# A change to a kernel

A Trainium2 kernel in raw Bass. Each change is traced through the code before it is run; then its result is given, and at the end why.

## The inputs

From the reference program:

~~~python
kernel_name = 'mk_conv_preact_d2_conv_nchw256_r4_c5e8cd'
~~~

The reference program's inputs, by name, type and shape:

~~~text
x: float32 [32, 64, 28, 28]
L0_conv_w1: float32 [256, 64, 3, 3]
L0_conv_bn1_scale: float32 [256]
L0_conv_bn1_bias: float32 [256]
L0_conv_bn1_mean: float32 [256]
L0_conv_bn1_var: float32 [256]
L0_conv_w2: float32 [256, 64, 3, 3]
L0_conv_bn2_scale: float32 [256]
L0_conv_bn2_bias: float32 [256]
L0_conv_bn2_mean: float32 [256]
L0_conv_bn2_var: float32 [256]
L0_conv_lambdas: float32 [4]
L1_conv_masks: float32 [8, 128, 128]
L1_conv_conv_w: float32 [1, 3, 7, 7]
L1_conv_in_gamma: float32 [64]
L1_conv_in_beta: float32 [64]
~~~

## The kernel

This version passes the check below. Parts that the changes do not touch are left out, as marked.

~~~python
from contextlib import ExitStack
import numpy as np
import concourse.bass as bass
from concourse import mybir
ALU = mybir.AluOpType
ACT = mybir.ActivationFunctionType
AX_X = mybir.AxisListType.X
F32 = mybir.dt.float32
BF16 = mybir.dt.bfloat16
F16 = mybir.dt.float16
P = 128
B, C, H, W = 32, 64, 28, 28
# ... lines 13 to 18 stand in the diff
PAD = (H + 2) * PW
KS = 9
CH = 4
CP = CH * W
NJ = H // CH
MB, MH, MW = 8, 128, 128
KW = 7
NCH = 3
EPS = 1e-5
ROUND = 1.5 * 2.0 ** 23
IMG = 2046.0
GATE = 1024.0
BASE = 1324.0
MID = 144.0 / GATE
REACH = 600.0
# ... lines 34 to 42 stand in the diff
K_RW = K_SEL + 64
K_N = K_RW + CH * CP
Q_SCALE, Q_BIAS, Q_MEAN, Q_VAR, Q_LAM, Q_GAMMA, Q_BETA, Q_N = 0, 4, 8, 12, 16, 18, 19, 20
CLEARED = 5
BIG = 1024
LOW = 512 - HALF
AT_GROUP = 496
AT_ATT = 392
def wait(eng, sem, count):
    if count > 0:
        eng.wait_ge(sem, count)
def has(t):
    return 0 <= t < NT
def build(nc, x, w1, w2, par, scale1, masks, band_w, cst, out):
# ... lines 57 to 62 left out
    with ctx:
        def sb(name, shape, dt):
            return ctx.enter_context(nc.sbuf_tensor(name, shape, dt))
        def sem(name):
            return ctx.enter_context(nc.semaphore(name))
        X = sb("X", [P, NT, HW], F32)
        o = sb("o", [P, NT, HW], F32)
        signs = sb("signs", [P, HW], F16)
        E = sb("E", [P, 2, PAD], F16)
        round1 = sb("round1", [P, HW], F32)
        first = sb("first", [P, 2, HW], F16)
        round2 = sb("round2", [P, 2, HW], F16)
        gate0 = sb("gate0", [P, 2, HW], F16)
        S2 = sb("S2", [P, 2, 2, PAD], F16)
# ... lines 77 to 103 left out
        w2t = sb("w2t", [P, 9, 2 * 64], F16)
        wa = sb("wa", [P, 2, 2, 3, 64], BF16)
        join_w = sb("join_w", [P, P], F16)
        half_w = sb("half_w", [P, P], F16)
        cs = sb("cs", [P, K_N], F32)
        band = sb("band", [CP, NCH * 3 * CH, W], F32)
        prm = sb("prm", [P, Q_N], F32)
# ... lines 111 to 113 left out
        shf = sb("shf", [P, 4], F32)
# ... lines 115 to 118 left out
        thr = sb("thr", [P, 2], F32)
        flip_row = sb("flip_row", [P, P], F16)
        flip_col = sb("flip_col", [P, 2], F32)
# ... lines 122 to 125 left out
        kap = sb("kap", [P, 2], F32)
        kaps = sb("kaps", [P, 1], F32)
        beta = sb("beta", [P, 1], F32)
# ... lines 129 to 131 left out
        warm = sb("warm", [P, HALF], F16)
        idle = sb("idle", [P, 4], F32)
        mh = sb("mh", [MW, MB, H], F32)
        mhw = sb("mhw", [CP, MB + 2, NJ], F32)
        mlo = sb("mlo", [CP, MB, NJ], F32)
        mT = sb("mT", [CP, B, NJ], F32)
        mR = sb("mR", [CP, 2, CP], F32)
        def late(t, n, rows=P):
            return o[0:rows, :, :].rearrange("p t n -> p (t n)")[:, t * HW:t * HW + n]
# ... lines 141 to 147 stand in the diff
        big = [ctx.enter_context(nc.psum_tensor(f"big{i}", [P, BIG], F32)) for i in range(3)]
        small = [ctx.enter_context(nc.psum_tensor(f"small{i}", [P, 512], F32)) for i in range(2)]
        SLOT = {"c2_0": 0, "c1_1": 0, "c1_0": 1, "y": 1, "c2_1": 2, "join": 2}
# ... lines 151 to 166 stand in the diff
            sem(n) for n in ("w2_signs", "w2_sums", "w2_flips", "w2_ready", "col_read"))
        cleared, prep, prep_pow, bn1_ready = sem("cleared"), sem("prep"), sem("prep_pow"), sem("bn1_ready")
        parts_ready, mix_ready, beta_ready, beta_sum = (
            sem(n) for n in ("parts_ready", "mix_ready", "beta_ready", "beta_sum"))
        mask_h, mask_hs, mask_hw, mask_mix, mask_turned, mask_rows = (
            sem(n) for n in ("mask_h", "mask_hs", "mask_hw", "mask_mix", "mask_turned", "mask_rows"))
        mask_stored, half_ready, mix_prep = sem("mask_stored"), sem("half_ready"), sem("mix_prep")
        stats = [sem(f"stats{i}") for i in range(3)]
        local = [sem(f"local{i}") for i in range(3)]
        group1, group2 = sem("group1"), sem("group2")
        mean1, mean2 = sem("mean1"), sem("mean2")
        steps1, steps2 = sem("steps1"), sem("steps2")
        var1, var2 = sem("var1"), sem("var2")
        rstd1, rstd2, shift2 = sem("rstd1"), sem("rstd2"), sem("shift2")
        bias1, shift1, square1 = sem("bias1"), sem("shift1"), sem("square1")
        signed, joined, packed = sem("signed"), sem("joined"), sem("packed")
        conv1_done, rounded1, whole1, parted1 = sem("conv1_done"), sem("rounded1"), sem("whole1"), sem("parted1")
        gated0, gated = sem("gated0"), sem("gated")
        conv2_done, rounded2, whole2, split = sem("conv2_done"), sem("rounded2"), sem("whole2"), sem("split")
# ... lines 186 to 207 left out
        def _(sp):
# ... lines 209 to 218 left out
            def store_attention(t):
                if has(t) and t % 2:
                    sp.wait_ge(sigm, t // 2 + 1)
                    sp.dma_start(a_group[t // 2], att_s[:, :]).then_inc(att_stored, 16)
            def load_attention(t):
                if not has(t):
                    return
                sp.wait_ge(att_stored, (t // 2 + 1) * 16)
                wait(sp, o_ready, t - 1)
                for i in range(2):
                    sp.dma_start(att_b[64 * i:64 * i + 64, t % 2, :],
                                 a_dram[t * 2 + i].partition_broadcast(64)).then_inc(att_bc[t % 2], 16)
            def store_out(t):
                if not has(t):
                    return
                if t < POOL_SUMS:
                    sp.wait_ge(fin_added, t + 1)
                else:
# ... lines 237 to 246 stand in the diff
            load_x(3)
            sp.dma_start(band[:, :, :], band_w).then_inc(band_in, 16)
            for t in range(4, NT):
                load_x(t)
            for g in range(2):
                sp.wait_ge(mask_rows, g + 1)
                sp.dma_start(m_dram.rearrange("(g b) (j n) -> g (b j) n", g=2, n=CP)[g], mR[:, g, :])\
                  .then_inc(mask_stored, 16)
            sp.wait_ge(mask_stored, 32)
# ... lines 256 to 268 left out
            sp.wait_ge(stored, NT * 16)
        @block.gpsimd
        def _(pool):
            def clear_borders():
                flat = S2[:, :, :, :].rearrange("p a q n -> p (a q) n")
                inside = flat[:, :, 2 * PW - 1:2 * PW + 1]
                sides = bass.AP(inside.tensor, inside.offset, [list(inside.ap[0]), list(inside.ap[1]),
                                                               [PW, H - 1], [1, 2]])
                pool.memset(flat[:, :, 0:PW + 1], 0.0).then_inc(cleared, 1)
# ... lines 278 to 296 stand in the diff
                then(pool.tensor_tensor(rest[:, 0, :], alpha_s[:, :], part[:, 0, :], ALU.subtract))
# ... lines 298 to 303 stand in the diff
                    for r in range(2):
                        for n in range(3):
                            pool.tensor_scalar(wa[:, i, r, n, :], cs[:, K_SEL:K_SEL + 64], part[:, n, r:r + 1],
                                               -2.0 * GATE if i else 2.0, ALU.mult, ALU.mult).then_inc(mix_ready, 1)
            def power1(n):
                a, z = BATCHES[n]
                pool.wait_ge(var1, n + 1)
                pool.tensor_tensor(r1[:, a:z], ve1[:, a:z], mhalf[:, 0:z - a], ALU.pow).then_inc(rstd1, 1)
            def make_bias1(n):
                a, z = BATCHES[n]
                pool.wait_ge(beta_ready, 1)
                pool.wait_ge(rstd1, n + 1)
                pool.tensor_tensor(nmr1[:, a:z], nm1[:, a:z], r1[:, a:z], ALU.mult).then_inc(shift1, 1)
                pool.wait_ge(shift1, n + 1)
                pool.tensor_scalar(b1[:, a:z], nmr1[:, a:z], beta[:, :], None, ALU.add).then_inc(bias1, 1)
# ... lines 319 to 345 left out
            def scale3(t):
# ... lines 347 to 354 left out
                pool.tensor_tensor(nsc3[:, one], r3[:, one], ng5[:, :], ALU.mult).then_inc(nscale3, 1)
                pool.wait_ge(nscale3, t + 1)
                pool.tensor_scalar(bi3[:, one], mv[:, 2, t, 0:1], nsc3[:, one], g5[:, 1:2], ALU.mult, ALU.add)\
                    .then_inc(scale3_ready, 1)
                pool.tensor_scalar(sc3[:, one], nsc3[:, one], -1.0, None, ALU.mult).then_inc(scale3_ready, 1)
            def last_sum(t):
                if has(t):
                    pool.wait_ge(fin_relu, t + 1)
                    pool.tensor_tensor(o[:, t, :], o[:, t, :], X[:, t, :], ALU.add).then_inc(fin_added, 1)
            pool.memset(mhalf[:, :], -0.5).then_inc(half_ready, 1)
            pool.memset(E[:, :, :], 0.0).then_inc(cleared, 1)
            pool.wait_ge(half_ready, 1)
            pool.wait_ge(prep, 1)
# ... lines 368 to 381 stand in the diff
                last_sum(k - 7)
                scale3(k - 6)
                if k in BATCH_STEP:
                    power1(BATCH_STEP[k])
                    make_bias1(BATCH_STEP[k])
                power2(k - 1)
# ... lines 388 to 405 left out
        def _(act):
            def sign_x(t):
                if not has(t):
                    return
                act.wait_ge(mean1, batch(t) + 1)
                wait(act, joined, t)
                act.activation(signs[:, :], X[:, t, :], ACT.Sign, bias=nm1[:, t:t + 1]).then_inc(signed, 1)
            def pack_signs(t):
                if not has(t):
                    return
                if t == 0:
# ... lines 417 to 432 stand in the diff
                    return
                act.wait_ge(conv2_done, t * 2 + hh + 1)
                wait(act, whole2, t * 2 + hh - 1)
                wait(act, split, t * 2 + hh - 1)
                act.activation(round2[:, hh, :], sums(f"c2_{hh}"), ACT.Copy, bias=BASE - MID).then_inc(rounded2, 1)
            def move_back(t, hh):
                if not has(t):
                    return
                act.wait_ge(rounded2, t * 2 + hh + 1)
                wait(act, y_done, (t - 2) * 2 + hh + 1)
                act.activation(RD[:, t % 2, hh, 0, :], round2[:, hh, :], ACT.Copy, bias=-BASE).then_inc(whole2, 1)
# ... lines 444 to 449 left out
            def normalise2(t):
                if has(t):
                    act.wait_ge(shift2, t + 1)
                    act.activation(o[:, t, :], X[:, t, :], ACT.Identity, bias=nmr2[:, t:t + 1],
                                   scale=r2[:, t:t + 1]).then_inc(norm2, 1)
            def sigmoid(t):
                if has(t) and t % 2:
                    act.wait_ge(att_done, t // 2 + 1)
                    wait(act, att_stored, t // 2 * 16)
                    act.activation(att_s[:, :], small[0][0:4 * NJ, AT_ATT:AT_ATT + CP], ACT.Sigmoid).then_inc(sigm, 1)
            def repeat_picks():
                act.wait_ge(cst_rest, 16)
                act.activation(picks[:, :, :], cs[0:4 * NJ, K_ID:K_ID + 4 * NJ].unsqueeze(2)
                               .to_broadcast([4 * NJ, 4 * NJ, 64]), ACT.Copy).then_inc(picks_ready, 1)
            def last_relu(t):
                if has(t):
                    act.wait_ge(scale3_ready, 2 * t + 2)
                    act.activation(o[:, t, :], o[:, t, :], ACT.Relu, bias=bi3[:, t:t + 1],
                                   scale=sc3[:, t:t + 1]).then_inc(fin_relu, 1)
            def sign_w1(q):
                act.wait_ge(w1_in[q], 16)
# ... lines 471 to 491 stand in the diff
                move_back(k, 0)
                if has(k + 1):
                    round_sums1(k + 1, 0)
                sigmoid(k - 3)
                round_sums2(k, 1)
                move_back(k, 1)
                if has(k + 1):
                    round_sums1(k + 1, 1)
                sign_x(k + 2)
# ... lines 501 to 515 left out
        def _(dve):
# ... lines 517 to 521 left out
            def stats_x(t):
                if has(t):
                    dve.wait_ge(x_in[t], 16)
                    stats_of(t, 0, X[:, t, :])
# ... lines 526 to 536 left out
            def group_terms(n, a, z, nm, ve, mean, chain, count, var):
                ps = group_at(n, z - a).rearrange("p (t m) -> p m t", m=2)
                dve.tensor_scalar(nm[:, a:z], ps[:, 0, :], -1.0, None, ALU.mult).then_inc(mean, 1)
                dve.tensor_scalar(veps[:, n, a:z], ps[:, 1, :], EPS, None, ALU.add).then_inc(chain, 1)
                dve.tensor_tensor(dm[:, n, a:z], mv[:, n, a:z, 0], ps[:, 0, :], ALU.subtract).then_inc(chain, 1)
                dve.wait_ge(chain, 2 * count)
                if z - a == 1:
                    dve.scalar_tensor_tensor(ve[:, a:z], dm[:, n, a:z], dm[:, n, a:z], veps[:, n, a:z],
                                             ALU.mult, ALU.add).then_inc(var, 1)
                    return
                dve.tensor_tensor(dm2[:, a:z], dm[:, n, a:z], dm[:, n, a:z], ALU.mult).then_inc(square1, 1)
                dve.wait_ge(square1, count - 2)
                dve.tensor_tensor(ve[:, a:z], dm2[:, a:z], veps[:, n, a:z], ALU.add).then_inc(var, 1)
            def terms1(n):
                dve.wait_ge(group1, n + 1)
                group_terms(0, *BATCHES[n], nm1, ve1, mean1, steps1, n + 1, var1)
            def terms2(t):
                if has(t):
# ... lines 555 to 571 stand in the diff
                    wait(dve, y_done, (t - 2) * 2 + hh + 1)
                    dve.scalar_tensor_tensor(RD[:, t % 2, hh, 1, :], round2[:, hh, :], BASE, sums(f"c2_{hh}"),
                                             ALU.subtract, ALU.subtract).then_inc(split, 1)
            def finish_block(t):
                if has(t):
                    dve.wait_ge(y_done, 2 * t + 2)
                    dve.wait_ge(rstd1, batch(t) + 1)
                    wait(dve, x1_ready, t - 1)
                    dve.scalar_tensor_tensor(acc0[:, t % 2, :], X[:, t, :], r1[:, t:t + 1], sums("y"),
                                             ALU.mult, ALU.add).then_inc(y_added, 1)
            def add_x(t):
                dve.wait_ge(block_relu, t + 1)
                dve.wait_ge(x1_ready, t)
                dve.tensor_tensor(X[:, t, :], X[:, t, :], acc0[:, t % 2, :], ALU.add).then_inc(x1_ready, 1)
# ... lines 586 to 590 left out
            def reduce_chunks(t, n):
# ... lines 592 to 596 left out
                ps = small[1 - n % 2][0:CP, 0:nj * (P + 2)].rearrange("p (j m) -> p j m", m=P + 2)
                dst = [red[:, t // 2 % 2, c, 1 + j0:1 + j0 + nj, 2 * (t % 2):2 * (t % 2) + 2] for c in range(2)]
# ... lines 599 to 601 left out
            def attend_last(t):
                dve.wait_ge(att_spread, t - POOL_ATTENDS + 1)
                dve.tensor_tensor(o[:, t, :], o[:, t, :], big[t % 2][:, LOW:LOW + HW], ALU.mult).then_inc(o_last, 1)
            def last_sum(t):
                dve.wait_ge(fin_relu, t + 1)
                dve.tensor_tensor(o[:, t, :], o[:, t, :], X[:, t, :], ALU.add).then_inc(fin_last, 1)
            n_prep = [0]
            def link(ins):
                n_prep[0] += 1
                ins.then_inc(prep, 1)
                dve.wait_ge(prep, n_prep[0])
            def scales():
                dve.wait_ge(prep_pow, 1)
                link(dve.tensor_tensor(inv[:, :], prm[:, Q_SCALE:Q_SCALE + 4], rs[:, :], ALU.mult))
# ... lines 616 to 628 stand in the diff
                link(dve.tensor_scalar(at_near[:, :], at_near[:, :], 0.0, None, ALU.is_gt))
                link(dve.scalar_tensor_tensor(thr[:, :], near[:, :], 0.5, at_near[:, :], ALU.add, ALU.subtract))
            def sign_weights(q):
                dve.wait_ge(scale_sign, 1)
                dve.wait_ge(w1_signs, q + 1)
# ... lines 634 to 682 stand in the diff
            dve.memset(half_w[64:P, 64:P], 1.0).then_inc(half_ones, 1)
            dve.wait_ge(par_in, 16)
            dve.tensor_scalar(pv[:, :], prm[:, Q_VAR:Q_VAR + 4], EPS, None, ALU.add).then_inc(prep, 1)
            n_prep[0] += 1
            stats_x(0)
            scales()
# ... lines 689 to 728 stand in the diff
                    stats_x(t)
            stats_o(10)
            add_x(15)
            stats_x1(15)
            reduce_chunks(14, 0)
            terms2(15)
# ... lines 735 to 748 left out
        def _(pe):
            def group_1(n):
                a, z = BATCHES[n]
                pe.wait_ge(local[0], z)
                wait(pe, var1, n)
                if n >= 3:
                    wait(pe, pooled, 3 * (a - 4))
                pe.matmul(group_at(0, z - a), cs[:, K_PAIR:K_PAIR + P],
                          mv[:, 0, a:z, :].rearrange("p t m -> p (t m)"), start=True, stop=True).then_inc(group1, 1)
            def group_2(t):
                if not has(t):
                    return
                pe.wait_ge(local[1], t + 1)
                wait(pe, pooled, 3 * t - 4)
                wait(pe, sigm, (t - 1) // 2)
                pe.matmul(group_at(1), cs[:, K_PAIR:K_PAIR + P], mv[:, 1, t, :], start=True, stop=True)\
                  .then_inc(group2, 1)
            def join(t):
# ... lines 767 to 775 stand in the diff
                at = (row0 + dy) * PW + dx
                return bass.AP(src.tensor, src.offset + at, [list(src.ap[0]), [PW, RH], [1, W]])
            def conv1(t, q):
# ... lines 779 to 787 stand in the diff
                                       w1t[64 * hh:64 * hh + 64, q, s, :],
                                       window(RH * hh, s // 3, s % 3, E[64 * hh:64 * hh + 64, t % 2, :]),
# ... lines 790 to 800 stand in the diff
                                           w2t[64 * r:64 * r + 64, s, 64 * q:64 * q + 64],
                                           window(RH * hh, s // 3, s % 3, S2[64 * r:64 * r + 64, t % 2, q, :]),
                                           start=(s == 0), stop=(s == 8))
                mm.then_inc(conv2_done, 1)
            def mix(t, hh):
                if not has(t):
                    return
                pe.wait_ge(split, 2 * t + hh + 1)
                if has(t + 1):
                    pe.wait_ge(gated, 2 * t + 3)
                pe.wait_ge(whole2, 2 * t + hh + 1)
                if t == 0 and hh == 0:
                    pe.wait_ge(mix_ready, 12)
                at = LOW + HALF * hh
                for m in range(6):
                    r, n = m // 3, m % 3
                    for i in range(2):
                        mm = pe.matmul(big[SLOT["y"]][64 * i:64 * i + 64, at:at + HALF], wa[:, i, r, n, :],
# ... lines 819 to 821 left out
            def turn(t, n):
# ... lines 823 to 833 left out
                for j in range(3 * n, min(3 * n + 3, NJ)):
                    at = (j - 3 * n) * (P + 2)
                    mm = pe.matmul(small[1 - n % 2][0:CP, at:at + P + 2], o[:, t, CP * j:CP * (j + 1)],
                                   cs[:, K_ID:K_ID + P + 2], start=True, stop=True)
                mm.then_inc(turned, 1)
            def attention(t):
# ... lines 840 to 845 left out
                for m in range(9):
                    c, dj = m // 3, m % 3
                    mm = pe.matmul(small[0][0:4 * NJ, AT_ATT:AT_ATT + CP],
# ... lines 849 to 852 left out
            def keep_clock(n, bank):
                for _ in range(n):
                    pe.matmul(bank[:, LOW:512], warm[:, 0:P], warm[:, :], start=True, stop=True)
            def spread_attention(t):
# ... lines 857 to 860 left out
                for at in range(0, HW, CP):
                    row = at // CP * 4 + 2 * (t % 2)
                    for a, b in ((at, min(at + CP, HALF)), (max(at, HALF), at + CP)):
                        if a < b:
                            mm = pe.matmul(big[t % 2][:, LOW + a:LOW + b],
                                           picks[:, row:row + 2, :].rearrange("p r c -> p (r c)"),
                                           att_s[:, a - at:b - at], start=True, stop=True)
# ... lines 868 to 874 stand in the diff
                mm.then_inc(mask_h, 1)
            def resize_mask_w():
                pe.wait_ge(mask_hs, 1)
                pe.wait_ge(cst_rest, 16)
                pe.wait_ge(var1, 3)
                for k in range(CH):
                    mm = pe.matmul(small[1][0:CP, 0:MB * NJ], cs[:, K_RW + CP * k:K_RW + CP * (k + 1)],
# ... lines 882 to 888 stand in the diff
                                   mT[:, 16 * g:16 * g + 16, :].rearrange("p b j -> p (b j)"),
                                   cs[0:CP, K_ID:K_ID + CP], start=True, stop=True)
                mm.then_inc(mask_turned, 1)
# ... lines 892 to 902 stand in the diff
                                       start=(s == 0), stop=(s == 8))
                mm.then_inc(w2_sums, 1)
# ... lines 905 to 933 stand in the diff
                    group_1(BATCH_STEP[k])
# ... lines 935 to 956 stand in the diff
            attention(13)
            for n in range(3):
                turn(14, n)
            pe.wait_ge(split, 2 * NT)
            keep_clock(8, big[2])
            group_2(15)
            keep_clock(10, big[2])
            for n in range(3):
                turn(15, n)
            keep_clock(3, big[2])
            attention(15)
            keep_clock(2, big[2])
            for t in range(POOL_ATTENDS, NT):
                spread_attention(t)
def resize_weights(n_in, n_out):
# ... lines 972 to 974 left out
    at = (np.arange(n_out, dtype=f) + f(0.5)) * inv - f(0.5)
    w = np.maximum(f(0), f(1) - np.abs(at[None, :] - np.arange(n_in, dtype=f)[:, None]) / kernel)
    return (w / w.sum(axis=0, keepdims=True)).astype(f)
def constants():
    cst = np.zeros((P, K_N), np.float32)
# ... lines 980 to 991 left out
def kernel(x, L0_conv_w1, L0_conv_bn1_scale, L0_conv_bn1_bias, L0_conv_bn1_mean, L0_conv_bn1_var, L0_conv_w2,
# ... lines 993 to 998 left out
    w2 = np.asarray(L0_conv_w2).reshape(2, 2, 64, C, 9)
    w2_l = np.ascontiguousarray(w2.transpose(1, 3, 4, 0, 2)).reshape(P, 2 * 9 * 64)
    prm = np.zeros((P, Q_N), np.float32)
    for at, one, two in ((Q_SCALE, L0_conv_bn1_scale, L0_conv_bn2_scale), (Q_BIAS, L0_conv_bn1_bias, L0_conv_bn2_bias),
                         (Q_MEAN, L0_conv_bn1_mean, L0_conv_bn2_mean), (Q_VAR, L0_conv_bn1_var, L0_conv_bn2_var)):
# ... lines 1004 to 1006 left out
    prm[:, Q_GAMMA] = np.tile(np.asarray(L1_conv_in_gamma), 2)
    prm[:, Q_BETA] = np.tile(np.asarray(L1_conv_in_beta), 2)
# ... lines 1009 to 1031 left out
~~~

## The check

Each version is built for the chip and then run in the instruction-level simulator with its race detector on. The run must end, and the outputs must be finite and agree with the reference within bounds. A version can fail by a data race, a semaphore race, a deadlock, NaN or inf, wrong values, a read of memory that it has not written, or a refusal by the build. The simulator fills memory that was never written with NaN and refuses most reads of bytes that still belong to an earlier tile.

## Change 1, to the kernel above

~~~diff
--- before.py
+++ after.py
@@ -13,6 +13,7 @@
 HW = H * W
 HALF = HW // 2
 RH = H // 2
+TOP = RH + 1
 NT = B // 2
 G = 4
 PW = W + 2
@@ -34,9 +35,9 @@
 SELECTED = 5.0
 K_PAIR = 0
 K_JOIN = K_PAIR + P
-K_RH = K_JOIN + P
-K_FIRST = K_RH + H
-K_ID = K_FIRST
+K_FIRST = K_JOIN + P
+K_RH = K_FIRST
+K_ID = K_RH + H
 K_MEAN = K_ID + P
 K_FOLD = K_MEAN + 2
 K_SEL = K_FOLD + P
@@ -141,7 +142,9 @@
         w1f = late(4, 2 * KS * P).rearrange("p (q n) -> p q n", q=2)
         w2f = late(7, 2 * 9 * 64)
         mfull = late(9, MB * MW, MH).rearrange("p (b w) -> p b w", w=MW)
-        scale_f = late(15, 2 * P)
+        scale_row = sb("scale_row", [1, 2 * P], F32)
+        row_s = sb("row_s", [1, 2 * P], F16)
+        ones_row = sb("ones_row", [1, P], F16)
         w1s = sb("w1s", [P, 2, KS, P], F16)
         scale_s = sb("scale_s", [P, 2 * P], F16)
         w2s = sb("w2s", [P, 9, 2 * 64], F16)
@@ -151,16 +154,20 @@
         def sums(name, first_half=0, halves=2):
             at = LOW + HALF * first_half
             return big[SLOT[name]][:, at:at + halves * HALF]
-        def inside(padded):
-            at = padded[:, PW + 1:PW + 1 + (H - 1) * PW + W]
-            return bass.AP(at.tensor, at.offset, [list(at.ap[0]), [PW, H], [1, W]])
+        def c1(t, q):
+            return "c2_1" if t == 0 and q == 1 else f"c1_{q}"
+        def inside(padded, row=0, rows=H):
+            at = padded[:, PW + 1 + row * PW:PW + 1 + (row + rows - 1) * PW + W]
+            return bass.AP(at.tensor, at.offset, [list(at.ap[0]), [PW, rows], [1, W]])
         def group_at(n, t=1):
             return small[1 - n][:, AT_GROUP:AT_GROUP + 2 * t]
         x_in = [sem(f"x_in{t}") for t in range(NT)]
         w1_in = [sem(f"w1_in{q}") for q in range(2)]
         w2_in, par_in, cst_in, mask_in, band_in = (
             sem(n) for n in ("w2_in", "par_in", "cst_in", "mask_in", "band_in"))
-        cst_rest, scale_in, half_ones = sem("cst_rest"), sem("scale_in"), sem("half_ones")
+        cst_rest, row_in, half_ones = sem("cst_rest"), sem("row_in"), sem("half_ones")
+        row_signed, row_spread, ones_ready = sem("row_signed"), sem("row_spread"), sem("ones_ready")
+        top1, parted_top, gated_top = sem("top1"), sem("parted_top"), sem("gated_top")
         w1_signs, w1_ready, join_ready = sem("w1_signs"), sem("w1_ready"), sem("join_ready")
         scale_sign = sem("scale_sign")
         w2_signs, w2_sums, w2_flips, w2_ready, col_read = (
@@ -237,10 +244,11 @@
                     sp.wait_ge(fin_last, t - POOL_SUMS + 1)
                 sp.dma_start(out_v[t], o[:, t, :]).then_inc(stored, 16)
             load_x(0)
+            sp.dma_start(cs[:, 0:K_FIRST], cst[:, 0:K_FIRST]).then_inc(cst_in, 16)
             for q in range(2):
                 sp.dma_start(w1f[:, q, :], w1[:, q, :]).then_inc(w1_in[q], 16)
+            sp.dma_start(w2f, w2).then_inc(w2_in, 16)
             load_x(1)
-            sp.dma_start(w2f, w2).then_inc(w2_in, 16)
             sp.dma_start(cs[:, K_FIRST:K_N], cst[:, K_FIRST:K_N]).then_inc(cst_rest, 16)
             sp.dma_start(mfull, masks.rearrange("b h w -> h b w")).then_inc(mask_in, 16)
             load_x(2)
@@ -278,19 +286,27 @@
                 pool.memset(flat[:, :, PAD - PW - 1:PAD], 0.0).then_inc(cleared, 1)
                 pool.memset(sides, 0.0).then_inc(cleared, 1)
                 pool.memset(red[:, :, :, :, :], 0.0).then_inc(cleared, 1)
-            def mix_scales():
-                steps = [0]
-                def then(ins):
-                    steps[0] += 1
-                    ins.then_inc(mix_prep, 1)
-                    pool.wait_ge(mix_prep, steps[0])
+            n_mix = [0]
+            def then(ins):
+                n_mix[0] += 1
+                ins.then_inc(mix_prep, 1)
+                pool.wait_ge(mix_prep, n_mix[0])
+            def fold_scales():
                 pool.wait_ge(par_in, 16)
                 pool.wait_ge(bn1_ready, 1)
+                then(pool.tensor_tensor(kap[:, :], shf[:, 2:4], prm[:, Q_LAM:Q_LAM + 2], ALU.mult))
+                pool.tensor_tensor(kaps[:, :], kap[:, 0:1], kap[:, 1:2], ALU.add).then_inc(beta_sum, 1)
                 then(pool.tensor_tensor(alpha[:, :], inv[:, 2:4], prm[:, Q_LAM:Q_LAM + 2], ALU.mult))
                 then(pool.tensor_scalar(ng5[:, :], prm[:, Q_GAMMA:Q_GAMMA + 1], -SELECTED, None, ALU.mult))
                 then(pool.tensor_scalar(g5[:, :], prm[:, Q_GAMMA:Q_GAMMA + 2], SELECTED, None, ALU.mult))
-                then(pool.tensor_tensor(kap[:, :], shf[:, 2:4], prm[:, Q_LAM:Q_LAM + 2], ALU.mult))
-                pool.tensor_tensor(kaps[:, :], kap[:, 0:1], kap[:, 1:2], ALU.add).then_inc(beta_sum, 1)
+            def flip_weights():
+                pool.wait_ge(w2_signs, 1)
+                pool.wait_ge(w2_flips, 2)
+                for a, z in ((0, 5), (5, 9)):
+                    pool.tensor_tensor(w2t[:, a:z, :], w2s[:, a:z, :],
+                                       flip_row[:, :].unsqueeze(1).to_broadcast([P, z - a, P]), ALU.mult)\
+                        .then_inc(w2_ready, 1)
+            def mix_parts():
                 pool.wait_ge(col_read, 1)
                 then(pool.tensor_tensor(alpha_s[:, :], alpha[:, :], flip_col[:, :], ALU.mult))
                 then(pool.tensor_copy(part[:, 0, :], alpha_s[:, :]))
@@ -298,6 +314,22 @@
                 then(pool.tensor_copy(part[:, 1, :], rest[:, 0, :]))
                 then(pool.tensor_tensor(rest[:, 1, :], rest[:, 0, :], part[:, 1, :], ALU.subtract))
                 then(pool.tensor_copy(part[:, 2, :], rest[:, 1, :]))
+            def mix_masks():
+                pool.wait_ge(mask_hs, 4)
+                n_r = B // MB
+                m_v = mT[:, :, :].rearrange("p (b r) j -> p b r j", r=n_r)
+                for r in range(n_r):
+                    at = (r + 0.5) / n_r - 0.5
+                    lo = 0 if at < 0 else 1
+                    hi_w = at + 1 if at < 0 else at
+                    pool.tensor_scalar(mlo[:, :, :], mhw[:, lo:lo + MB, :], 1.0 - hi_w, None, ALU.mult)\
+                        .then_inc(mask_mix, 1)
+                    pool.wait_ge(mask_mix, 3 * r + 1)
+                    pool.tensor_scalar(m_v[:, :, r, :], mhw[:, lo + 1:lo + 1 + MB, :], hi_w, None, ALU.mult)\
+                        .then_inc(mask_mix, 1)
+                    pool.wait_ge(mask_mix, 3 * r + 2)
+                    pool.tensor_tensor(m_v[:, :, r, :], m_v[:, :, r, :], mlo[:, :, :], ALU.add).then_inc(mask_mix, 1)
+                    pool.wait_ge(mask_mix, 3 * r + 3)
             def mix_weights():
                 pool.wait_ge(cst_rest, 16)
                 for i in range(2):
@@ -368,14 +400,17 @@
             pool.tensor_tensor(rs[:, :], pv[:, :], mhalf[:, 0:4], ALU.pow).then_inc(prep_pow, 1)
             power1(0)
             clear_borders()
+            fold_scales()
+            flip_weights()
             power1(1)
-            mix_scales()
+            mix_parts()
             mix_weights()
+            make_bias1(0)
+            mix_masks()
+            make_bias1(1)
             power1(2)
-            for n in range(3):
-                make_bias1(n)
+            make_bias1(2)
             pool.wait_ge(cleared, CLEARED)
-            pool.wait_ge(mask_mix, 8)
             for k in range(1, NT):
                 attend(k - 5)
                 add_x(k - 1)
@@ -417,16 +452,28 @@
                     act.wait_ge(cleared, 1)
                 act.wait_ge(joined, t + 1)
                 wait(act, conv1_done, t * 2 - 2)
+                if t == 1:
+                    for hh in range(2):
+                        p = act.activation(inside(E[:, t % 2, :], RH * hh, RH),
+                                           small[hh][:, 0:HALF].rearrange("p (h w) -> p h w", w=W), ACT.Copy)
+                    p.then_inc(packed, 1)
+                    return
                 act.activation(inside(E[:, t % 2, :]), sums("join").rearrange("p (h w) -> p h w", w=W), ACT.Copy)\
                    .then_inc(packed, 1)
             def round_sums1(t, q):
                 act.wait_ge(conv1_done, t * 2 + q + 1)
                 wait(act, whole1, t * 2 + q)
-                act.activation(round1[:, :], sums(f"c1_{q}"), ACT.Copy, bias=ROUND, scale=1.0 / IMG)\
+                act.activation(round1[:, :], sums(c1(t, q)), ACT.Copy, bias=ROUND, scale=1.0 / IMG)\
                    .then_inc(rounded1, 1)
                 act.wait_ge(rounded1, t * 2 + q + 1)
                 wait(act, parted1, t * 2 + q - 1)
                 wait(act, gated0, t * 2 + q - 1)
+                if t == 0:
+                    act.activation(first[:, q, 0:TOP * W], round1[:, 0:TOP * W], ACT.Copy, bias=-ROUND)\
+                       .then_inc(top1, 1)
+                    act.activation(first[:, q, TOP * W:HW], round1[:, TOP * W:HW], ACT.Copy, bias=-ROUND)\
+                       .then_inc(whole1, 1)
+                    return
                 act.activation(first[:, q, :], round1[:, :], ACT.Copy, bias=-ROUND).then_inc(whole1, 1)
             def round_sums2(t, hh):
                 if not has(t):
@@ -471,21 +518,22 @@
                 act.activation(w1s[:, q, :, :].rearrange("p s o -> p (s o)"), w1f[:, q, :], ACT.Sign)\
                    .then_inc(w1_signs, 1)
             act.dma_start(prm[:, :], par).then_inc(par_in, 16)
-            act.dma_start(cs[:, 0:K_FIRST], cst[:, 0:K_FIRST]).then_inc(cst_in, 16)
-            act.dma_start(scale_f, scale1.partition_broadcast(P)).then_inc(scale_in, 16)
+            act.dma_start(scale_row[:, :], scale1.unsqueeze(0)).then_inc(row_in, 16)
             act.wait_ge(half_ready, 1)
             act.activation(idle[:, :], mhalf[:, 0:4], ACT.Sign)
-            act.wait_ge(scale_in, 16)
-            act.activation(scale_s[:, :], scale_f, ACT.Sign).then_inc(scale_sign, 1)
+            act.wait_ge(row_in, 16)
+            act.activation(row_s[:, :], scale_row[:, :], ACT.Sign).then_inc(row_signed, 1)
+            act.wait_ge(row_spread, 1)
+            act.activation(scale_s[:, :], small[0][:, 0:2 * P], ACT.Copy).then_inc(scale_sign, 1)
             sign_x(0)
             sign_w1(0)
             pack_signs(0)
             sign_w1(1)
-            sign_x(1)
             act.wait_ge(w2_in, 16)
             act.activation(w2s[:, :, :].rearrange("p s o -> p (s o)"), w2f, ACT.Sign).then_inc(w2_signs, 1)
             for q in range(2):
                 round_sums1(0, q)
+            sign_x(1)
             pack_signs(1)
             for k in range(NT):
                 round_sums2(k, 0)
@@ -555,17 +603,29 @@
                     dve.wait_ge(group2, t + 1)
                     group_terms(1, t, t + 1, nm2, ve2, mean2, steps2, t + 1, var2)
             def gates(t, q):
+                row = TOP if t == 0 else 0
+                at = row * W
                 dve.wait_ge(whole1, t * 2 + q + 1)
-                dve.tensor_scalar(gate0[:, q, :], first[:, q, :], thr[:, q:q + 1], GATE, ALU.is_gt, ALU.mult)\
+                dve.tensor_scalar(gate0[:, q, at:HW], first[:, q, at:HW], thr[:, q:q + 1], GATE, ALU.is_gt, ALU.mult)\
                    .then_inc(gated0, 1)
-                dve.scalar_tensor_tensor(sums(f"c1_{q}"), first[:, q, :], -IMG, sums(f"c1_{q}"), ALU.mult, ALU.add)\
-                   .then_inc(parted1, 1)
+                ps = sums(c1(t, q))[:, at:HW]
+                dve.scalar_tensor_tensor(ps, first[:, q, at:HW], -IMG, ps, ALU.mult, ALU.add).then_inc(parted1, 1)
                 dve.wait_ge(parted1, t * 2 + q + 1)
                 wait(dve, conv2_done, t * 2 - 2)
-                dve.scalar_tensor_tensor(inside(S2[:, t % 2, q, :]),
-                                         sums(f"c1_{q}").rearrange("p (h w) -> p h w", w=W), thr[:, q:q + 1],
-                                         gate0[:, q, :].rearrange("p (h w) -> p h w", w=W), ALU.is_gt, ALU.add)\
+                dve.scalar_tensor_tensor(inside(S2[:, t % 2, q, :], row, H - row),
+                                         ps.rearrange("p (h w) -> p h w", w=W), thr[:, q:q + 1],
+                                         gate0[:, q, at:HW].rearrange("p (h w) -> p h w", w=W), ALU.is_gt, ALU.add)\
                    .then_inc(gated, 1)
+            def gates_top(q):
+                n = TOP * W
+                dve.wait_ge(top1, q + 1)
+                dve.tensor_scalar(gate0[:, q, 0:n], first[:, q, 0:n], thr[:, q:q + 1], GATE, ALU.is_gt, ALU.mult)
+                ps = sums(c1(0, q))[:, 0:n]
+                dve.scalar_tensor_tensor(ps, first[:, q, 0:n], -IMG, ps, ALU.mult, ALU.add).then_inc(parted_top, 1)
+                dve.wait_ge(parted_top, q + 1)
+                dve.scalar_tensor_tensor(inside(S2[:, 0, q, :], 0, TOP), ps.rearrange("p (h w) -> p h w", w=W),
+                                         thr[:, q:q + 1], gate0[:, q, 0:n].rearrange("p (h w) -> p h w", w=W),
+                                         ALU.is_gt, ALU.add).then_inc(gated_top, 1)
             def split_sums(t, hh):
                 if has(t):
                     dve.wait_ge(rounded2, t * 2 + hh + 1)
@@ -616,13 +676,14 @@
                 link(dve.tensor_tensor(mshift[:, :], prm[:, Q_MEAN:Q_MEAN + 4], inv[:, :], ALU.mult))
                 dve.tensor_tensor(shf[:, :], prm[:, Q_BIAS:Q_BIAS + 4], mshift[:, :], ALU.subtract)\
                    .then_inc(bn1_ready, 1)
-            def thresholds():
+            def nearest():
                 dve.wait_ge(bn1_ready, 1)
                 link(dve.scalar_tensor_tensor(near[:, :], inv[:, 0:2], -1.0, inv[:, 0:2], ALU.mult, ALU.max))
                 link(dve.tensor_scalar(ainv[:, :], near[:, :], 1e-30, None, ALU.max))
                 link(dve.reciprocal(near[:, :], ainv[:, :]))
                 link(dve.scalar_tensor_tensor(at_near[:, :], shf[:, 0:2], -1.0, near[:, :], ALU.mult, ALU.mult))
                 link(dve.tensor_scalar(near[:, :], at_near[:, :], REACH, -REACH, ALU.min, ALU.max))
+            def thresholds():
                 link(dve.tensor_scalar(near[:, :], near[:, :], ROUND, ROUND, ALU.add, ALU.subtract))
                 link(dve.tensor_tensor(at_near[:, :], near[:, :], ainv[:, :], ALU.mult))
                 link(dve.tensor_tensor(at_near[:, :], at_near[:, :], shf[:, 0:2], ALU.add))
@@ -634,49 +695,36 @@
                 dve.tensor_tensor(w1t[:, q, :, :], w1s[:, q, :, :],
                                   scale_s[:, q * P:(q + 1) * P].unsqueeze(1).to_broadcast([P, KS, P]), ALU.mult)\
                    .then_inc(w1_ready, 1)
-            def flip_weights():
+            def flip_rows():
                 dve.wait_ge(w2_sums, 1)
                 dve.tensor_scalar(flip_row[:, :], small[0][:, 0:P], 0.0, 0.5, ALU.is_ge, ALU.subtract)\
                    .then_inc(w2_flips, 1)
                 dve.wait_ge(w2_flips, 1)
-                dve.scalar_tensor_tensor(w2t[:, :, :], w2s[:, :, :], 2.0 / GATE,
-                                         flip_row[:, :].unsqueeze(1).to_broadcast([P, 9, P]),
-                                         ALU.mult, ALU.mult).then_inc(w2_ready, 1)
+                dve.tensor_scalar(flip_row[:, :], flip_row[:, :], 2.0 / GATE, None, ALU.mult).then_inc(w2_flips, 1)
             def flip_columns():
                 dve.wait_ge(w2_sums, 2)
-                dve.tensor_scalar(flip_col[:, :], small[1][:, 0:2], 0.0, 0.5, ALU.is_ge, ALU.subtract)\
+                dve.wait_ge(beta_sum, 2)
+                dve.tensor_scalar(flip_col[:, :], big[0][:, 0:2], 0.0, 0.5, ALU.is_ge, ALU.subtract)\
                    .then_inc(col_read, 1)
             def keep_beta():
                 dve.wait_ge(beta_sum, 2)
-                dve.tensor_copy(beta[:, :], small[1][:, 0:1]).then_inc(beta_ready, 1)
+                dve.tensor_copy(beta[:, :], big[0][:, 8:9]).then_inc(beta_ready, 1)
             def keep_mask_h():
                 dve.wait_ge(mask_h, 1)
                 dve.tensor_copy(mh[:, :, :].rearrange("p b h -> p (b h)"), small[0][:, 0:MB * H])\
                    .then_inc(mask_hs, 1)
-            def mask_work():
+            def keep_mask_hw():
                 dve.wait_ge(mask_hw, 1)
                 ps = small[1][0:CP, 0:MB * NJ].rearrange("p (b j) -> p b j", j=NJ)
                 dve.tensor_copy(mhw[:, 1:MB + 1, :], ps).then_inc(mask_hs, 1)
                 dve.tensor_copy(mhw[:, 0, :], ps[:, 0, :]).then_inc(mask_hs, 1)
                 dve.tensor_copy(mhw[:, MB + 1, :], ps[:, MB - 1, :]).then_inc(mask_hs, 1)
-                dve.wait_ge(mask_hs, 4)
-                n_r = B // MB
-                m_v = mT[:, :, :].rearrange("p (b r) j -> p b r j", r=n_r)
-                for r in range(n_r):
-                    at = (r + 0.5) / n_r - 0.5
-                    lo = 0 if at < 0 else 1
-                    hi_w = at + 1 if at < 0 else at
-                    dve.tensor_scalar(mlo[:, :, :], mhw[:, lo:lo + MB, :], 1.0 - hi_w, None, ALU.mult)\
-                       .then_inc(mask_mix, 1)
-                    dve.wait_ge(mask_mix, 2 * r + 1)
-                    dve.scalar_tensor_tensor(m_v[:, :, r, :], mhw[:, lo + 1:lo + 1 + MB, :], hi_w, mlo[:, :, :],
-                                             ALU.mult, ALU.add).then_inc(mask_mix, 1)
-                    dve.wait_ge(mask_mix, 2 * r + 2)
             def keep_mask_rows():
                 dve.wait_ge(mask_turned, 1)
                 for g in range(2):
                     dve.tensor_copy(mR[:, g, :], small[0][0:CP, CP * g:CP * (g + 1)]).then_inc(mask_rows, 1)
             dve.memset(warm[:, :], 0.0).then_inc(warm_ready, 1)
+            dve.memset(ones_row[:, :], 1.0).then_inc(ones_ready, 1)
             dve.memset(half_w[0:64, 64:P], 0.0).then_inc(half_ones, 1)
             dve.memset(half_w[64:P, 0:64], 0.0).then_inc(half_ones, 1)
             dve.memset(half_w[0:64, 0:64], 1.0).then_inc(half_ones, 1)
@@ -689,40 +737,44 @@
             terms1(0)
             dve.wait_ge(cst_in, 16)
             dve.tensor_copy(join_w[:, :], cs[:, K_JOIN:K_JOIN + P]).then_inc(join_ready, 1)
+            nearest()
             sign_weights(0)
+            thresholds()
+            sign_weights(1)
             stats_x(1)
-            sign_weights(1)
-            thresholds()
+            dve.wait_ge(cleared, CLEARED)
+            gates_top(0)
             terms1(1)
-            flip_weights()
+            flip_rows()
+            gates_top(1)
             flip_columns()
-            dve.wait_ge(cleared, CLEARED)
-            gates(0, 0)
-            keep_mask_h()
-            gates(0, 1)
+            keep_beta()
+            for q in range(2):
+                gates(0, q)
             stats_x(2)
-            stats_x(3)
             for k in range(NT):
                 stats_o(k - 6)
                 split_sums(k, 0)
                 if k == 0:
-                    terms1(2)
+                    stats_x(3)
                 if k in BATCH_STEP:
                     terms1(BATCH_STEP[k])
                 stats_x1(k - 1)
                 reduce_chunks(k - 2, 0)
                 if has(k + 1):
                     gates(k + 1, 0)
+                if k == 0:
+                    keep_mask_h()
                 split_sums(k, 1)
+                if k == 0:
+                    terms1(2)
+                    keep_mask_hw()
                 terms2(k - 1)
-                if k == 0:
-                    mask_work()
                 if has(k + 1):
                     gates(k + 1, 1)
+                finish_block(k)
                 if k == 0:
-                    keep_beta()
                     keep_mask_rows()
-                finish_block(k)
                 reduce_chunks(k - 2, 1)
                 reduce_chunks(k - 2, 2)
                 for t in X_STATS.get(k, ()):
@@ -767,9 +819,14 @@
                 if not has(t):
                     return
                 pe.wait_ge(signed, t + 1)
-                wait(pe, split if t > 1 else packed, 2 * t - 2 if t > 1 else t)
+                if t == 1:
+                    pe.wait_ge(w2_flips, 1)
+                    pe.wait_ge(var1, 2)
+                else:
+                    wait(pe, split, 2 * t - 2)
                 for hh in range(2):
-                    mm = pe.matmul(sums("join", hh, 1), join_w[:, :], signs[:, HALF * hh:HALF * (hh + 1)],
+                    dst = small[hh][:, 0:HALF] if t == 1 else sums("join", hh, 1)
+                    mm = pe.matmul(dst, join_w[:, :], signs[:, HALF * hh:HALF * (hh + 1)],
                                    start=True, stop=True)
                 mm.then_inc(joined, 1)
             def window(row0, dy, dx, src):
@@ -779,9 +836,10 @@
                 pe.wait_ge(packed, t + 1)
                 if q == 0:
                     wait(pe, y_added, t - 1)
+                    wait(pe, gated, 2 * t - 1)
                 else:
                     wait(pe, split, 2 * t - 1)
-                acc = big[SLOT[f"c1_{q}"]]
+                acc = big[SLOT[c1(t, q)]]
                 for s in range(KS):
                     for hh in range(2):
                         mm = pe.matmul(acc[:, LOW + HALF * hh:LOW + HALF * (hh + 1)],
@@ -790,11 +848,18 @@
                                        start=(s == 0), stop=(s == KS - 1))
                 mm.then_inc(conv1_done, 1)
             def conv2(t, hh):
-                pe.wait_ge(gated, 2 * t + 2)
+                if t == 0 and hh == 0:
+                    pe.wait_ge(gated_top, 2)
+                    pe.wait_ge(beta_ready, 1)
+                    pe.wait_ge(w2_ready, 1)
+                else:
+                    pe.wait_ge(gated, 2 * t + 2)
                 if hh == 1 and has(t + 1):
                     pe.wait_ge(packed, t + 2)
                 acc = big[SLOT[f"c2_{hh}"]]
                 for s in range(9):
+                    if t == 0 and hh == 0 and s == 5:
+                        pe.wait_ge(w2_ready, 2)
                     for r in range(2):
                         for q in range(2):
                             mm = pe.matmul(acc[64 * q:64 * q + 64, LOW + HALF * r:LOW + HALF * (r + 1)],
@@ -868,7 +933,7 @@
                 mm.then_inc(att_spread, 1)
             def resize_mask():
                 pe.wait_ge(mask_in, 16)
-                pe.wait_ge(w2_flips, 1)
+                pe.wait_ge(packed, 2)
                 for b in range(MB):
                     mm = pe.matmul(small[0][:, b * H:(b + 1) * H], mfull[:, b, :], cs[:, K_RH:K_RH + H],
                                    start=True, stop=True)
@@ -882,7 +947,7 @@
                                    mh[:, :, k:H:CH], start=(k == 0), stop=(k == CH - 1))
                 mm.then_inc(mask_hw, 1)
             def turn_mask():
-                pe.wait_ge(mask_mix, 8)
+                pe.wait_ge(mask_mix, 12)
                 pe.wait_ge(mask_hs, 1)
                 for g in range(2):
                     mm = pe.matmul(small[0][0:CP, CP * g:CP * (g + 1)],
@@ -892,11 +957,9 @@
             def sum_weights(across):
                 pe.wait_ge(w2_signs, 1)
                 pe.wait_ge(half_ones, 4)
-                if across:
-                    pe.wait_ge(var1, 2)
                 for s in range(9):
                     if across:
-                        mm = pe.matmul(small[1][:, 0:2], w2s[:, s, :], half_w[:, 0:P:64],
+                        mm = pe.matmul(big[0][:, 0:2], w2s[:, s, :], half_w[:, 0:P:64],
                                        start=(s == 0), stop=(s == 8))
                     else:
                         mm = pe.matmul(small[0][:, 0:P], half_w[:, :], w2s[:, s, :],
@@ -905,29 +968,32 @@
             def fold_beta():
                 pe.wait_ge(beta_sum, 1)
                 pe.wait_ge(cst_rest, 16)
-                pe.wait_ge(mask_hs, 4)
-                pe.matmul(small[1][:, 0:1], cs[:, K_FOLD:K_FOLD + P], kaps[:, :],
+                pe.matmul(big[0][:, 8:9], cs[:, K_FOLD:K_FOLD + P], kaps[:, :],
                           start=True, stop=True).then_inc(beta_sum, 1)
+            def spread_row():
+                pe.wait_ge(ones_ready, 1)
+                pe.wait_ge(row_signed, 1)
+                pe.matmul(small[0][:, 0:2 * P], ones_row[:, :], row_s[:, :], start=True, stop=True)\
+                  .then_inc(row_spread, 1)
             pe.wait_ge(warm_ready, 1)
-            keep_clock(14, big[0])
+            keep_clock(10, big[0])
+            spread_row()
+            keep_clock(3, big[0])
             pe.wait_ge(cst_in, 16)
             group_1(0)
-            keep_clock(4, big[0])
+            keep_clock(3, big[0])
             pe.wait_ge(join_ready, 1)
             join(0)
             keep_clock(6, big[0])
             pe.wait_ge(w1_ready, 1)
             conv1(0, 0)
-            group_1(1)
             pe.wait_ge(w1_ready, 2)
             conv1(0, 1)
+            group_1(1)
             sum_weights(False)
             sum_weights(True)
+            fold_beta()
             join(1)
-            resize_mask()
-            pe.wait_ge(col_read, 1)
-            keep_clock(8, small[1])
-            pe.wait_ge(w2_ready, 1)
             for k in range(NT):
                 conv2(k, 0)
                 if k in BATCH_STEP:
@@ -935,22 +1001,22 @@
                 if has(k + 1):
                     conv1(k + 1, 0)
                 if k == 0:
+                    resize_mask()
                     group_1(2)
                 attention(k - 3)
                 turn(k - 2, 0)
                 conv2(k, 1)
-                if k == 0:
-                    resize_mask_w()
                 if k == 1:
                     pe.wait_ge(mask_rows, 2)
                 group_2(k - 1)
                 if has(k + 1):
                     conv1(k + 1, 1)
                 if k == 0:
-                    fold_beta()
-                    turn_mask()
+                    resize_mask_w()
                 for hh in range(2):
                     mix(k, hh)
+                if k == 0:
+                    turn_mask()
                 turn(k - 2, 1)
                 turn(k - 2, 2)
                 join(k + 2)
~~~

### Trace

1. Hunks in diff order.
 - `TOP` = 15; `K_RH` moves behind `K_FIRST` = 256.
 - `scale_f` gives way to `scale_row`, `row_s`, `ones_row`; new `c1(t, q)`, and `inside` takes rows.
 - Semaphores `row_in`, `row_signed`, `row_spread`, `ones_ready`, `top1`, `parted_top`, `gated_top` are added.
 - SP loads in a new order. Pool gets `fold_scales`, `flip_weights`, `mix_parts`, `mix_masks`.
 - ACT splits `round_sums1(0, q)`; `pack_signs(1)` reads `small`.
 - DVE gets `gates_top`, split `flip_rows`, and reads `flip_col` and `beta` from `big[0]`.
 - PE: `join(1)` into `small`, new waits in conv1/conv2, sums and fold in `big[0]`, mask work moved.

2. Constants. `cst_in` now covers columns 0:256, K_PAIR and K_JOIN only. `resize_mask` reads K_RH, now in the `cst_rest` part, with no such wait of its own. PE runs `fold_beta` earlier, which has `pe.wait_ge(cst_rest, 16)`. Covered.

3. Scale row. The DMA fills `scale_row`, ACT signs it (`row_signed`), DVE fills `ones_row` (`ones_ready`), and PE waits for both and writes small[0] columns 0:256 with K=1. Each output is 1 × sign, exact in f16. ACT copies it after `row_spread`. The next writer of small[0] is `sum_weights(False)`, behind `w2_signs`, which ACT raises after that copy. The Trainium skill's PSUM page calls the ACT queue strict FIFO. Added SBUF is 1024+512+256 bytes, small; the total cannot be formed.

4. PSUM slots at t=0. LOW = 120, so sums occupy 120:904. conv1(0,0) uses big[1] and conv1(0,1) uses big[2], where join(0) stood; `packed` ≥ 1 says ACT has read it. ACT and DVE take the same slot through `c1`. conv2(0,1) also writes big[2], but waits `gated` ≥ 2, after gates(0,1). conv1(1,0) rewrites big[1]: does conv2(0,0) still order it? It no longer waits `gated`, but `wait(pe, gated, 2 * t - 1)` gives 1, so gates(0,0) has finished. conv1(1,1) uses big[0] and waits `split` ≥ 1. For t=8, the wait for 15 is already below the 16 of conv2(7,0).

5. conv2(0,0) after `gated_top` 2. The window for hh=0 reads padded rows dy..dy+13, at most 15, so image rows 0..14. `gates_top` writes `inside(..., 0, TOP)`, rows 0..14. The later gates(0, q) starts at row 15, padded row 16, disjoint from the read. Borders: DVE waits `cleared` 5 before gates_top (E, two edges, sides, red make five). Closed to the row.

6. `first`, `gate0`, `round1`. ACT writes first[0:420] with `top1`, the rest with `whole1`; gates_top reads only 0:420. round1 is rewritten for q=1 after `whole1` ≥ 1. At t=1, `parted1` ≥ 1 and `gated0` ≥ 1 cover q=0, and 2 covers q=1; both come after gates_top on the DVE FIFO. In gates_top the gate0 write has no increment, yet the third instruction reads it. Can it be stale? Another DVE instruction lies between, the `parted_top` one, and its completion is waited for. The skill's Vector page says one intervening op or a semaphore removes the stale read.

7. big[0] small results. `sum_weights(True)` writes columns 0:2, `fold_beta` column 8, starting a new group in the same bank after the first group has ended; cleared bits do not alter data. DVE waits `w2_sums` 2 and `beta_sum` 2 before reading either, so no PE write runs beside it. conv2(0,0) waits `beta_ready`, raised after both DVE reads. No bank collision.

8. join(1). It writes small[0] and small[1], columns 0:392. `w2_flips` ≥ 1 closes the DVE read of small[0]; `var1` ≥ 2 closes the group read of small[1]. ACT reads both into E[:,1]; `resize_mask` waits `packed` 2, and group_1(2) stands behind it.

9. Weights. flip_row becomes ±0.5 then ±1/1024, exact in f16. Pool waits `w2_flips` 2 and `w2_signs`, fills taps 0:5 and 5:9 with one increment each. PE waits 1, then 2 at s=5. The product equals the old one. All operands are SBUF, legal for Pool.

10. Start order for deadlock.
 - DVE: stats_x(1), cleared, gates_top(0) (`top1` 1 from conv1(0,0)), terms1(1) (group_1(1) after conv1(0,1)), flip_rows, gates_top(1), flip_columns.
 - PE: conv1(0,1) needs `w1_ready` 2, raised before gates_top(0); the sums need `w2_signs`, which ACT gives before round_sums1; fold_beta needs Pool's fold_scales, reached before flip_weights.
 - ACT: round_sums1(0,*) then sign_x(1), needing `mean1` 2 from terms1(1), which waits on nothing after sign_x. join(1) follows. No cycle.

11. k=0 loop. PE: conv2(0,0), conv1(1,0), resize_mask, group_1(2), conv2(0,1), conv1(1,1), resize_mask_w, mix, turn_mask, join(2). DVE: split(0,0), stats_x(3), gates(1,0), keep_mask_h, split(0,1), terms1(2), keep_mask_hw, gates(1,1), finish_block, keep_mask_rows. group_1(2) needs stats through its batch end; BATCHES is left out, but stats 2 and 3 both precede terms1(2) as before, and split(0,0) needs only conv2(0,0). resize_mask_w needs `mask_hs` 1 and `var1` 3, both ahead of keep_mask_hw. Mix needs `mix_ready` 12, which Pool gives before mix_masks. turn_mask needs `mask_mix` 12 from four trips of 3, after `mask_hs` 4. finish_block needs `y_done` from mix, ahead of turn_mask.

12. Mask values and rows. Pool computes mlo, then the hi term, then the sum, each with its wait 3r+1, 3r+2, 3r+3; r=0 has lo 0 and hi 0.625, as in the removed code. small[0] is rewritten by turn_mask after keep_mask_h, and by group_2(0) only after `mask_rows` 2.

13. Pool chains. `then` counts run on through fold_scales into mix_parts with one counter; `beta_sum` reaches 1 from Pool, 2 from PE, and PE's wait for 1 can only be met by Pool. make_bias1(0) precedes mix_masks, so the first block's bias does not hang on the mask.

14. Weighing. No place stays open. The riskiest new access is conv2(0,0) reading S2 while gates(0, q) writes its lower rows; `TOP` = RH + 1 with `gated_top` 2 closes it. The left-out lines (BATCHES, constants) leave some doubt; the forecast is a pass.

Verdict before the run: it passes the check (chance of passing: 83 in 100).

### Result

The version passed the check. It also gave the right result on a Trainium2 chip.

## Why change 1 passed

A near version failed with a data race:

~~~text
PsumBankConflict: PSUM bank conflict (core 0): DVE READ(big0) and the earlier PE WRITE(big0) both use PSUM bank 0, partitions 0-31, and nothing orders them: the earlier instruction is PE instruction #82 and engine DVE is only synchronized with PE instructions through #81.
Prior Instruction I-2490 :  PE Matmult wait:S[cst_rest]>=16 out=[dt.float32@big0_set+8:[[1024, 128], [1, 1]]] in=[dt.float32@kaps_set:[[1, 128], [1, 1]], dt.float32@cs_set+414:[[1054, 128], [1, 128]]] start_tensor_calc=True stop_tensor_calc=True tile_size=(128, 128) tile_position=(0, 0)  update:S[beta_sum]++1
[cut]
~~~

From that version to this one:

~~~diff
--- before.py
+++ after.py
@@ -704,4 +704,5 @@
             def flip_columns():
                 dve.wait_ge(w2_sums, 2)
+                dve.wait_ge(beta_sum, 2)
                 dve.tensor_scalar(flip_col[:, :], big[0][:, 0:2], 0.0, 0.5, ALU.is_ge, ALU.subtract)\
                    .then_inc(col_read, 1)
~~~

The change moves two small matmul results into one PSUM bank. `sum_weights(True)` writes `big[0][:, 0:2]`, and `fold_beta` then writes `big[0][:, 8:9]`. DVE reads columns 0:2 in `flip_columns`.

`dve.wait_ge(w2_sums, 2)` proves only that the sums are complete. PE goes straight on to `fold_beta`, whose matmul could write the bank while DVE reads it. The columns differ, but the Trainium skill's PSUM page sets the collision rule by bank and 32-partition quadrant, not by address.

The line that keeps this right is `dve.wait_ge(beta_sum, 2)` in `flip_columns`. Pool gives the first increment and the `fold_beta` matmul gives the second, so the read starts after that write. The next PE writer of `big[0]`, conv2(0, 0), waits `beta_ready`, which DVE raises in `keep_beta` after both reads.

The near version lacks exactly that wait. Its message names the pair: the DVE read of big0 against PE instruction #82, the matmul at `big0_set+8` that updates `beta_sum`, with DVE synchronized only through #81.

In the kernel before the change, the sums and the beta result were both in `small[1]`, and `fold_beta` waited `mask_hs` 4, which DVE reached after `flip_columns`.

The trace in hindsight. Step 7 decided it: it named both waits before either DVE read and the `beta_ready` wait before conv2(0,0). The near version's message confirms that the second wait is needed.

Step 12 also holds: `group_at(1)` is in `small[0]`, and group_2(0) is issued at k=1 after the wait for `mask_rows` 2; for r=0, (0.5/4 − 0.5) + 1 = 0.625. 

Step 11 rested on the left-out BATCHES; the pass settles that doubt for this build.

To carry over. When a small matmul result moves into a PSUM bank that PE writes again soon after, check that the reader waits for the last PE write to that bank and quadrant, not only for its own columns, and that the next writer waits for the read.
